# A change to a kernel

A Trainium2 kernel in Tile for eight cores. Each change is traced through the code before it is run; then its result is given, and at the end why.

## The inputs

From the reference program:

~~~python
kernel_name = 'mk_prb_d1_jaxref_r8_53a8ca'
_drawn_inputs = setup_float32
def setup_float32(seed: int=0):
    np.random.seed(seed)
    _w = jnp.asarray
    def _L0_attn_setup():
        import math
        import jax, jax.numpy as jnp
        import numpy as np
        B, T, C, H = (1, 512, 128, 16)
        HD = C // H
        def get_slopes(n):
            def pow2(n):
                start = 2 ** (-2 ** (-(math.log2(n) - 3)))
                return [start * start ** i for i in range(n)]
            if math.log2(n).is_integer():
                return pow2(n)
            cp2 = 2 ** math.floor(math.log2(n))
            return pow2(cp2) + get_slopes(2 * cp2)[0::2][:n - cp2]
        key = jax.random.key(0)
        ks = jax.random.split(key, 5)
        x = jax.random.normal(ks[0], (B, T, C), dtype=jnp.float32)
        mk = lambda k: 0.02 * jax.random.normal(k, (C, C), dtype=jnp.float32)
        return {'x': x, 'Wq': mk(ks[1]), 'bq': jnp.zeros((C,), jnp.float32), 'Wk': mk(ks[2]), 'bk': jnp.zeros((C,), jnp.float32), 'Wv': mk(ks[3]), 'bv': jnp.zeros((C,), jnp.float32), 'Wo': 0.02 / math.sqrt(24) * jax.random.normal(ks[4], (C, C), dtype=jnp.float32), 'bo': jnp.zeros((C,), jnp.float32)}
    _L0_attn_in = _L0_attn_setup()
    def _L0_ffn_setup():
        import jax, jax.numpy as jnp
        import numpy as np
        D_MODEL = 128
        HIDDEN = 512
        NUM_EXPERTS = 8
        TOP_K = 2
        DEPTH = 12
        DEPTH_SCALE = 1.0 / np.sqrt(DEPTH)
        key = jax.random.key(0)
        k_x, k_r, k_g, k_u, k_d = jax.random.split(key, 5)
        s_in = 1.0 / np.sqrt(D_MODEL)
        s_hid = 1.0 / np.sqrt(HIDDEN)
        return {'x': jax.random.normal(k_x, (2, 256, D_MODEL), dtype=jnp.float32), 'Wr': jax.random.normal(k_r, (D_MODEL, NUM_EXPERTS), dtype=jnp.float32) * s_in, 'Wg': jax.random.normal(k_g, (NUM_EXPERTS, D_MODEL, HIDDEN), dtype=jnp.float32) * s_in, 'Wu': jax.random.normal(k_u, (NUM_EXPERTS, D_MODEL, HIDDEN), dtype=jnp.float32) * s_in, 'Wd': jax.random.normal(k_d, (NUM_EXPERTS, HIDDEN, D_MODEL), dtype=jnp.float32) * s_hid}
    _L0_ffn_in = _L0_ffn_setup()
    _d = {'L0_attn_x': _L0_attn_in['x'], 'L0_attn_Wq': _L0_attn_in['Wq'], 'L0_attn_bq': _L0_attn_in['bq'], 'L0_attn_Wk': _L0_attn_in['Wk'], 'L0_attn_bk': _L0_attn_in['bk'], 'L0_attn_Wv': _L0_attn_in['Wv'], 'L0_attn_bv': _L0_attn_in['bv'], 'L0_attn_Wo': _L0_attn_in['Wo'], 'L0_attn_bo': _L0_attn_in['bo'], 'L0_ffn_Wr': _L0_ffn_in['Wr'], 'L0_ffn_Wg': _L0_ffn_in['Wg'], 'L0_ffn_Wu': _L0_ffn_in['Wu'], 'L0_ffn_Wd': _L0_ffn_in['Wd']}
    _x0 = _d['L0_attn_x']
    _d['L0_attn_x'] = jax.random.normal(jax.random.fold_in(jax.random.key(0), 1), (4, 1024, 128), dtype=_x0.dtype)
    del _x0
    return _d
def setup_float32(seed=0):
    import zlib
    import numpy as np
    out = dict(_drawn_inputs(seed))
    spreads = {'L0_attn_bq': (0.0, 0.8),
     'L0_attn_bk': (0.0, 0.8),
     'L0_attn_bv': (0.0, 0.8),
     'L0_attn_bo': (0.0, 0.1)}
    factors = {'L0_attn_Wq': 8.0, 'L0_attn_Wk': 8.0, 'L0_attn_Wv': 8.0, 'L0_attn_Wo': 8.0}
    for name, (base, spread) in spreads.items():
        noise = np.random.default_rng([zlib.crc32(name.encode()), seed]).standard_normal(out[name].shape)
        drawn = base * np.exp(spread * noise) if base else spread * noise
        out[name] = jnp.asarray(drawn.astype(out[name].dtype))
    for name, factor in factors.items():
        out[name] = (out[name] * factor).astype(out[name].dtype)
    return out
def setup_inputs():
    return {k: jnp.asarray(v).astype(jnp.bfloat16) for k, v in setup_float32(0).items()}
~~~

## The kernel

This version passes the check below.

~~~python
import math
import ml_dtypes
import numpy as np
import concourse.bass as bass
from concourse import mybir
BF = mybir.dt.bfloat16
F32 = mybir.dt.float32
U32 = mybir.dt.uint32
AF = mybir.ActivationFunctionType
ALU = mybir.AluOpType
AX = mybir.AxisListType
NH = 16
HD = 8
SC = 1.0 / math.sqrt(8.0)
CAP = 192
HC = CAP // 2
NBF = ml_dtypes.bfloat16
def input_shard_spec():
    return {"L0_attn_x": (("core_a", "core_b"), None, None)}
def _f32cols(a):
    a = np.ascontiguousarray(a.astype(np.float32))
    return a.view(np.uint16).view(NBF)
def _consts():
    slopes = np.array([2.0 ** (-0.5 * (i + 1)) for i in range(NH)], np.float64) * math.sqrt(8.0)
    s_hi = slopes.astype(NBF)
    s_mid = (slopes - s_hi.astype(np.float64)).astype(NBF)
    cc = np.zeros((4, 1024 + 512), NBF)
    k = np.arange(1024)
    q = 2 * np.arange(512)
    for o, v in ((0, k), (1024, q)):
        cc[0, o : o + len(v)] = 1.0
        cc[1, o : o + len(v)] = (v // 8) * 8 - 1024
        cc[2, o : o + len(v)] = v % 8 + 1
        cc[3, o : o + len(v)] = 1.0
    lw = np.zeros((3, 2, 2, 8, 16), NBF)
    for h in range(8):
        for g in range(2):
            a, b = s_hi[8 * g + h], s_mid[8 * g + h]
            lw[0, 1, g, h, 8:10] = 1.0
            lw[1, 1, g, h, 10:12] = 1.0
            lw[2, 1, g, h, 12:14] = 1.0
            lw[2, 0, g, h, 8:12] = np.array([a, b, a, b])
            lw[0:2, 0, g, h, 12] = -a
    hx = np.zeros((128, 8, 128), NBF)
    for h in range(8):
        hx[16 * h : 16 * h + 16, h] = 1.0
    st = np.zeros((128, CAP + 256), NBF)
    st[:, 0:CAP] = np.arange(CAP)[None, :]
    o = CAP
    st[:, o : o + 128] = (np.arange(128)[:, None] < np.arange(128)[None, :]).astype(np.float32)
    st[:, o + 128 : o + 256] = 1.0
    s2 = np.zeros((128, 8 + 8 + 32), np.float32)
    s2[:, 0:8] = np.arange(8)[None, :]
    s2[:, 8:16] = np.arange(8)[None, :] * CAP
    dyn = np.zeros((2, 128, 64 + 4), NBF)
    for hb in range(2):
        p = np.arange(128)[:, None]
        c = np.arange(64)[None, :]
        dyn[hb, :, 0:64] = np.where(p <= 2 * c + hb, 0.0, -30000.0)
        dyn[hb, :, 64:68] = _f32cols(np.tile(np.array([[1.0 - hb, float(hb)]]), (128, 1)))
    return cc, lw, hx, np.eye(128).astype(NBF), st, s2, dyn
def kernel(tc, ins, outs):
    nc = tc.nc
    x = ins["L0_attn_x"]
    out = outs[0]
    cc_np, lw_np, hx_np, id_np, st_np, s2_np, dyn_np = _consts()
    lw_d = nc.inline_tensor(lw_np, name="lw_const")
    hx_d = nc.inline_tensor(hx_np, name="hx_const")
    id_d = nc.inline_tensor(id_np, name="id_const")
    cc_d = nc.inline_tensor(cc_np, name="cc_const")
    st_d = nc.inline_tensor(st_np, name="st_const")
    s2_d = nc.inline_tensor(s2_np, name="s2_const")
    dyn_d = nc.inline_tensor(dyn_np, name="dyn_const")
    ydr = tc.dram_tile([8 * CAP, 128], BF, name="ydr")
    with (
        tc.sbuf_pool(name="cst", bufs=1) as cst,
        tc.sbuf_pool(name="wk", bufs=4) as wk,
        tc.psum_pool(name="ps", bufs=1) as ps,
    ):
        nc.scalar.preload_act_table_set("natural_log_exp_and_others")
        x_sb = cst.tile([128, 2, 4, 128], BF, name="x_sb")
        xv = x[0].rearrange("(a p i) c -> p a i c", a=2, i=4)
        nc.sync.dma_start(out=x_sb[:, 0], in_=xv[:, 0])
        nc.scalar.dma_start(out=x_sb[:, 1], in_=xv[:, 1])
        warm = cst.tile([128, 512], BF, name="warm")
        wk_p = cst.tile([128, 2, 8, 16], BF, name="wk_p")
        wq_p = cst.tile([128, 2, 2, 8, 16], BF, name="wq_p")
        lw = cst.tile([4, 2, 2, 8, 16], BF, name="lw")
        epsb = cst.tile([128, 1], F32, name="epsb")
        va = [cst.tile([128, 4, 16, 10], BF, name=f"va{a}") for a in range(2)]
        ph = [cst.tile([128, 16, 128], BF, name=f"ph{k}") for k in range(2)]
        nc.vector.memset(warm[:], 0.0)
        nc.vector.memset(lw[0:1], 0.0)
        nc.vector.memset(epsb[:], 1e-5)
        nc.vector.memset(wk_p[:], 0.0)
        nc.vector.memset(wq_p[:], 0.0)
        for a in range(2):
            nc.gpsimd.memset(va[a][:, :, :, 8:9], 1.0)
        for k in range(2):
            nc.vector.memset(ph[k][:, :, 0:64], 0.0)
        wps = ps.tile([128, 512], F32, name="wps", tag="gu", bufs=4)
        for _ in range(8):
            nc.tensor.matmul(wps[:], warm[:, 0:128], warm[:], start=True, stop=True)
        wqkv = cst.tile([128, 3, 128], BF, name="wqkv")
        cc = cst.tile([4, cc_np.shape[1]], BF, name="cc")
        ident_t = cst.tile([128, 128], BF, name="ident_t")
        ident = ident_t[:]
        hx = cst.tile([128, 8, 128], BF, name="hx")
        nc.sync.dma_start(out=lw[1:4], in_=lw_d[:, :, :, :, :])
        nc.sync.dma_start(out=cc[:], in_=cc_d[:, :])
        for n, k in enumerate(("bq", "bk")):
            nc.scalar.dma_start(out=lw[0:1, n, :, :, 0:8], in_=ins["L0_attn_" + k][:].rearrange("(o g h d) -> o g h d", o=1, g=2, h=8), allow_slow_non_contiguous=True)
        nc.sync.dma_start(out=ident, in_=id_d[:, :])
        nc.scalar.dma_start(out=wqkv[:, 1, :], in_=ins["L0_attn_Wk"][:, :])
        nc.sync.dma_start(out=wqkv[:, 0, :], in_=ins["L0_attn_Wq"][:, :])
        nc.scalar.dma_start(out=hx[:], in_=hx_d[:, :, :])
        nc.sync.dma_start(out=wqkv[:, 2, :], in_=ins["L0_attn_Wv"][:, :])
        pid = nc.gpsimd.partition_id()
        dyn = cst.tile([128, 68], BF, name="dyn")
        nc.gpsimd.dma_start(out=dyn[:], in_=dyn_d[bass.ds(pid % 2, 1), :, :].rearrange("o p f -> p (o f)"))
        cmask = dyn[:, 0:64]
        sel = dyn[:, 64:68].bitcast(F32)
        st = cst.tile([128, st_np.shape[1]], BF, name="st")
        nc.sync.dma_start(out=st[:], in_=st_d[:, :])
        iota = st[:, 0:CAP]
        tri = st[:, CAP : 128 + CAP]
        ones = st[:, 128 + CAP : 256 + CAP]
        one_row = st[0:1, 128 + CAP : 129 + CAP]
        wr = cst.tile([128, 8], BF, name="wr")
        nc.sync.dma_start(out=wr[:], in_=ins["L0_ffn_Wr"][:, :])
        s2 = cst.tile([128, s2_np.shape[1]], F32, name="s2")
        nc.sync.dma_start(out=s2[:], in_=s2_d[:, :])
        iota8 = s2[:, 0:8]
        ecap = s2[:, 8:16]
        wg = cst.tile([128, 8, 512], BF, name="wg")
        wu = cst.tile([128, 8, 512], BF, name="wu")
        wd = cst.tile([128, 8, 4, 128], BF, name="wd")
        bvr = cst.tile([1, 128], BF, name="bvr")
        nc.sync.dma_start(out=bvr[:], in_=ins["L0_attn_bv"][:].rearrange("(o c) -> o c", o=1))
        xq_res = cst.tile([128, 4, 128], BF, name="xq_res")
        x2 = x[0].rearrange("(t p two) c -> two p t c", two=2, p=128)
        wo = cst.tile([128, 128], BF, name="wo")
        bo = cst.tile([128, 128], BF, name="bo")
        gv = ins["L0_ffn_Wg"][:, :, :].rearrange("e p f -> p e f")
        uv = ins["L0_ffn_Wu"][:, :, :].rearrange("e p f -> p e f")
        dv = ins["L0_ffn_Wd"][:, :, :].rearrange("e (k p) c -> p e k c", p=128)
        for e in range(0, 8, 2):
            nc.sync.dma_start(out=wg[:, e : e + 2, :], in_=gv[:, e : e + 2, :])
            nc.sync.dma_start(out=wu[:, e : e + 2, :], in_=uv[:, e : e + 2, :])
            if e == 0:
                nc.sync.dma_start(out=wo[:], in_=ins["L0_attn_Wo"][:, :])
            for ee in (e, e + 1):
                nc.sync.dma_start(out=wd[:, ee], in_=dv[:, ee])
            if e == 0:
                nc.sync.dma_start(out=bo[:], in_=ins["L0_attn_bo"][:].rearrange("(o c) -> o c", o=1).broadcast_to([128, 128]))
        nc.gpsimd.tensor_copy(wk_p[:, :, :, 0:8], wqkv[:, 1, :].rearrange("p (g h d) -> p g h d", g=2, h=8))
        for par in range(2):
            nc.gpsimd.tensor_scalar_mul(wq_p[:, par, :, :, 0:8], wqkv[:, 0, :].rearrange("p (g h d) -> p g h d", g=2, h=8), sel[:, par : par + 1])
        nc.gpsimd.dma_start(out=xq_res[:], in_=x2[bass.ds(pid % 2, 1)].rearrange("o p t c -> (o p) t c"))
        stats = cst.tile([128, 8, 6], F32, name="stats")
        mv = [cst.tile([128, 4, 2], F32, name=f"mv{a}") for a in range(2)]
        rstd = [cst.tile([128, 4], F32, name=f"rstd{a}") for a in range(2)]
        lnv = [cst.tile([128, 4], F32, name=f"lnv{a}") for a in range(2)]
        xn = cst.tile([128, 8, 128], BF, name="xn")
        xT = [cst.tile([128, 512], BF, name=f"xT{a}") for a in range(2)]
        kT = [cst.tile([128, 2, 512], BF, name=f"kT{a}") for a in range(2)]
        qs = [cst.tile([128, 2, 256], BF, name=f"qs{a}") for a in range(2)]
        qpad = [[cst.tile([128, 8, 128], BF, name=f"qpad{g}_{t}") for t in range(4)] for g in range(2)]
        xq = cst.tile([128, 512], BF, name="xq")
        xq0 = cst.tile([128, 512], BF, name="xq0")
        kps, qps = [], []
        def consts(a):
            kp = [ps.tile([128, 512], F32, name="kp", tag="s", bufs=3) for _ in range(2)]
            kps.append(kp)
            qp = ps.tile([128, 2, 256], F32, name="qp", tag="gu", bufs=4)
            qps.append(qp)
            for g in range(2):
                nc.tensor.matmul(qp[:, g, :], lw[:, 0, g].rearrange("o h d -> o (h d)"), cc[:, 1024 + 256 * a : 1280 + 256 * a], start=(g == 0), stop=False, skip_group_check=True)
            for g in range(2):
                nc.tensor.matmul(kp[g][:], lw[:, 1, g].rearrange("o h d -> o (h d)"), cc[:, 512 * a : 512 * a + 512], start=True, stop=False, skip_group_check=True)
        last_exp = [None]
        def norm(a):
            for i in range(4):
                nc.vector.bn_stats(stats[:, 4 * a + i, :], x_sb[:, a, i, :])
            for i in range(4):
                nc.vector.bn_aggr(mv[a][:, i, :], stats[:, 4 * a + i, :])
            nc.scalar.activation(lnv[a][:], mv[a][:, :, 1], AF.Ln, bias=epsb[:])
            last_exp[0] = nc.scalar.activation(rstd[a][:], lnv[a][:], AF.Exp, scale=-0.5)
        def project(a):
            xT_ps = ps.tile([128, 4, 128], BF, name="xT_ps", tag="o" if a == 0 else "gu", bufs=1 if a == 0 else 4)
            for i in range(4):
                nc.vector.tensor_scalar(xn[:, 4 * a + i, :], x_sb[:, a, i, :], mv[a][:, i, 0:1], rstd[a][:, i : i + 1], ALU.subtract, ALU.mult)
                nc.tensor.transpose(xT_ps[:, i, :], xn[:, 4 * a + i, :], ident)
            nc.vector.tensor_copy(xT[a][:].rearrange("c (p i) -> c i p", i=4), xT_ps[:])
            ev = xT[a][:].rearrange("p (j two) -> p two j", two=2)
            for g in range(2):
                for par in range(2):
                    nc.tensor.matmul(qps[a][:, g, :], wq_p[:, par, g].rearrange("p h d -> p (h d)"), ev[:, par, :], start=False, stop=(par == 1), skip_group_check=True)
            for g in range(2):
                nc.tensor.matmul(kps[a][g][:], wk_p[:, g].rearrange("p h d -> p (h d)"), xT[a][:], start=False, stop=True, skip_group_check=True)
            nc.vector.tensor_copy(qs[a][:], qps[a][:])
            for g in range(2):
                nc.scalar.copy(kT[a][:, g, :], kps[a][g][:])
            vp = ps.tile([128, 4, 128], F32, name="vp", tag="gu", bufs=4)
            for i in range(4):
                nc.tensor.matmul(vp[:, i, :], xT[a][:, 128 * i : 128 * i + 128], wqkv[:, 2, :], start=True, stop=True)
            nc.scalar.copy(va[a][:, :, :, 0:8], vp[:].rearrange("p i (h d) -> p i h d", d=8))
        def pad(eng, g, t):
            q = qs[t // 2][:, g, 128 * (t % 2) : 128 * (t % 2) + 128]
            eng.tensor_tensor(qpad[g][t][:], q.rearrange("p (o q) -> p o q", o=1).broadcast_to([128, 8, 128]), hx[:], ALU.mult)
        norm(0)
        norm(1)
        with tc.issue_after(last_exp[0].ins):
            nc.scalar.preload_act_table_set("exp_and_others")
        consts(0)
        project(0)
        for g in range(2):
            pad(nc.vector, g, 1)
        for g in range(2):
            pad(nc.vector, g, 0)
        consts(1)
        project(1)
        for t in (3, 2):
            for g in range(2):
                pad(nc.gpsimd, g, t)
        def own():
            for a in range(2):
                ev = xT[a][:].rearrange("p (j two) -> p two j", two=2)
                sl = slice(256 * a, 256 * a + 256)
                nc.vector.tensor_scalar_mul(xq0[:, sl], ev[:, 0, :], sel[:, 0:1])
                nc.vector.scalar_tensor_tensor(xq[:, sl], ev[:, 1, :], sel[:, 1:2], xq0[:, sl], ALU.mult, ALU.add)
        bvc = cst.tile([128, 1], F32, name="bvc")
        resid = cst.tile([128, 4, 128], F32, name="resid")
        lg = cst.tile([128, 4, 8], F32, name="lg")
        mx = cst.tile([128, 4, 8], F32, name="mx")
        ix = cst.tile([128, 4, 8], U32, name="ix")
        ixf = cst.tile([128, 4, 2], F32, name="ixf")
        oh = cst.tile([128, 4, 2, 8], F32, name="oh")
        sm = cst.tile([128, 4, 8], BF, name="sm")
        base = cst.tile([128, 4, 8], F32, name="base")
        posm = cst.tile([128, 4, 8], F32, name="posm")
        slot = cst.tile([128, 4, 2], F32, name="slot")
        sidx = cst.tile([128, 4, 2], U32, name="sidx")
        ww = cst.tile([128, 4, 2], F32, name="ww")
        mo = [None] * 4
        xn_own = cst.tile([128, 4, 128], BF, name="xn_own")
        pm = cst.tile([128, 8, 4, CAP], BF, name="pm")
        xg = cst.tile([128, 8, CAP], BF, name="xg")
        yg = cst.tile([128, 4, 2, 128], BF, name="yg")
        ydv = ydr[:].rearrange("(e j p) c -> e p j c", j=2, p=HC)
        def route1():
            lg_ps = ps.tile([128, 4, 8], F32, name="lg_ps", tag="gu", bufs=4)
            for t in range(4):
                nc.tensor.matmul(lg_ps[:, t, :], xq[:, 128 * t : 128 * t + 128], wr[:], start=True, stop=True)
            xo_ps = ps.tile([128, 4, 128], BF, name="xo_ps", tag="gu", bufs=4)
            for t in range(4):
                nc.tensor.transpose(xo_ps[:, t, :], xq[:, 128 * t : 128 * t + 128], ident)
            nc.vector.tensor_copy(lg[:], lg_ps[:])
            for t in range(4):
                nc.vector.max(mx[:, t, :], lg[:, t, :])
            for t in range(4):
                nc.vector.max_index(ix[:, t, :], mx[:, t, :], lg[:, t, :])
            nc.vector.tensor_copy(ixf[:], ix[:, :, 0:2])
            i8b = iota8.rearrange("p (a b e) -> p a b e", a=1, b=1).broadcast_to([128, 4, 2, 8])
            ixb = ixf[:].rearrange("p t (k o) -> p t k o", o=1).broadcast_to([128, 4, 2, 8])
            nc.vector.tensor_tensor(oh[:], i8b, ixb, ALU.is_equal)
            nc.vector.tensor_tensor(sm[:], oh[:, :, 0, :], oh[:, :, 1, :], ALU.add)
            nc.vector.tensor_copy(xn_own[:], xo_ps[:])
        def route2():
            cum = ps.tile([128, 4, 8], F32, name="cum", tag="gu", bufs=4)
            for t in range(4):
                nc.tensor.matmul(cum[:, t, :], tri, sm[:, t, :], start=True, stop=(t == 0))
                for t2 in range(t):
                    nc.tensor.matmul(cum[:, t, :], ones, sm[:, t2, :], start=False, stop=(t2 == t - 1))
            nc.vector.scalar_tensor_tensor(posm[:], sm[:], -1024.0, cum[:], ALU.mult, ALU.add)
            nc.vector.tensor_scalar_add(posm[:], posm[:], 1024.0)
            ecb = ecap.rearrange("p (a e) -> p a e", a=1).broadcast_to([128, 4, 8])
            nc.vector.tensor_tensor(base[:], cum[:], ecb, ALU.add)
        dl = cst.tile([128, 4], F32, name="dl")
        ex = cst.tile([128, 4], F32, name="ex")
        dn = cst.tile([128, 4], F32, name="dn")
        def route4():
            nc.vector.tensor_tensor(dl[:], mx[:, :, 1], mx[:, :, 0], ALU.subtract)
        def route5():
            nc.scalar.activation(ex[:], dl[:], AF.Exp)
        bb = base[:].rearrange("p t (k e) -> p t k e", k=1).broadcast_to([128, 4, 2, 8])
        late = [
            lambda: nc.vector.tensor_tensor(oh[:], oh[:], bb, ALU.mult),
            lambda: nc.vector.tensor_scalar_add(dn[:], ex[:], 1.0),
            lambda: nc.vector.tensor_reduce(slot[:], oh[:], AX.X, ALU.add),
            lambda: nc.vector.reciprocal(dn[:], dn[:]),
            lambda: nc.vector.tensor_scalar_min(slot[:], slot[:], float(8 * CAP - 1)),
            lambda: nc.vector.tensor_scalar_mul(ww[:, :, 0], dn[:], float(0.5 / math.sqrt(12.0))),
            lambda: nc.vector.tensor_copy(sidx[:], slot[:]),
            lambda: nc.vector.tensor_tensor(ww[:, :, 1], ww[:, :, 0], ex[:], ALU.mult),
        ]
        def build(e, t):
            (nc.vector if e < 4 else nc.gpsimd).tensor_scalar(pm[:, e, t, :], iota, posm[:, t, e : e + 1], None, ALU.is_equal)
        gps, yps = {}, {}
        def gather(e):
            gp = ps.tile([128, 2, CAP], F32, name="gp", tag="gu", bufs=4)
            for ee in range(2):
                for t in range(4):
                    nc.tensor.matmul(gp[:, ee, :], xn_own[:, t, :], pm[:, e + ee, t, :], start=(t == 0), stop=(t == 3))
            gps[e] = gp
        def gather2(e):
            nc.vector.tensor_copy(xg[:, e : e + 2, :], gps.pop(e)[:])
        hs, gus, sgs = {}, {}, {}
        def chunk_mm(e, m):
            gu = ps.tile([128, 2, CAP], F32, name="gu", tag="gu", bufs=4)
            nc.tensor.matmul(gu[:, 0, :], wg[:, e, 128 * m : 128 * m + 128], xg[:, e, :], start=True, stop=True)
            nc.tensor.matmul(gu[:, 1, :], wu[:, e, 128 * m : 128 * m + 128], xg[:, e, :], start=True, stop=True)
            gus[(e, m)] = gu
        def chunk_act(e, m):
            gu = gus.pop((e, m))
            th = wk.tile([128, CAP], BF, name="th", tag="th", bufs=4)
            nc.scalar.activation(th[:], gu[:, 0, :], AF.Tanh, scale=0.5)
            sg = wk.tile([128, CAP], BF, name="sg", tag="sg", bufs=4)
            nc.vector.scalar_tensor_tensor(sg[:], th[:], 1.0, gu[:, 0, :], ALU.add, ALU.mult)
            sgs[(e, m)] = (sg, gu)
        def chunk_mul(e, m):
            sg, gu = sgs.pop((e, m))
            hh = wk.tile([128, CAP], BF, name="hh", tag="hh", bufs=10)
            nc.vector.tensor_tensor(hh[:], sg[:], gu[:, 1, :], ALU.mult)
            hs[(e, m)] = hh
        def down(e):
            yp = ps.tile([HC, 2, 128], F32, name="yp", tag="gu", bufs=4)
            for j in range(2):
                for m in range(4):
                    nc.tensor.matmul(yp[:, j, :], hs[(e, m)][:, HC * j : HC * j + HC], wd[:, e, m, :], start=(m == 0), stop=(m == 3))
            yps[e] = yp
        def down2(e):
            yp = yps.pop(e)
            ys = wk.tile([HC, 2, 128], BF, name="ys", tag="ys", bufs=3)
            nc.scalar.copy(ys[:], yp[:])
            nc.sync.dma_start(out=ydv[e], in_=ys[:])
        order = [1, 0, 3, 2]
        last_t = order[-1]
        def fetch():
            for t in order:
                for k in range(2):
                    nc.gpsimd.indirect_dma_start(out=yg[:, t, k, :], out_offset=None, in_=ydr[:, :], in_offset=bass.IndirectOffsetOnAxis(ap=sidx[:, t, k : k + 1], axis=0))
        fs = {}
        evs = [cst.tile([128, 8, 128], BF, name=f"every{t}") for t in range(4)]
        fins = [cst.tile([128, 128], BF, name=f"fin{t}") for t in range(4)]
        ov = out.rearrange("b (t p two) c -> t p b (two c)", two=2, p=128)
        def send(t):
            with tc.collective(replica_groups=[list(range(8))], shared_outs=[evs[t][:]], sems=1) as c:
                (recv,) = c.sems
                c.remote_dma_broadcast_einops(evs[t][:], fins[t][:], remote_sem=recv, repeat="R p f -> S p R f")
                c.wait_inc(recv, 16, acquire=[evs[t][:]])
            nc.sync.dma_start(out=ov[t], in_=evs[t][:].rearrange("p (b two) c -> p b (two c)", two=2))
        ul = []
        for t in order:
            us = [("d", 2 * t, g, hh) for g in range(2) for hh in range(2)] + [("h", 2 * t + 1, g, None) for g in range(2)]
            us += [("f", i, g, hh) for i in range(2 * t) for g in range(2) for hh in range(2)]
            for n, u in enumerate(us):
                ul.append((t, n == 0, n == len(us) - 1) + u)
        cm = cmask.rearrange("p (o c) -> p o c", o=1)
        st_s, st_p, st_o = {}, {}, {}
        def emit_s(n):
            t, first, last, kind, i, g, hh = ul[n]
            s = ps.tile([128, 512], F32, name="s", tag="s", bufs=3)
            st_s[n] = s
            kt = kT[i // 4][:, g, 128 * (i % 4) : 128 * (i % 4) + 128]
            if kind == "h":
                nc.tensor.matmul(s[:], kt, qpad[g][t][:, :, 64:128], start=True, stop=False)
                nc.tensor.matmul(s[:], ident, cm.broadcast_to([128, 8, 64]), start=False, stop=True)
            else:
                if kind == "d":
                    nc.tensor.matmul(s[:].rearrange("p (h q) -> p h q", h=4)[:, :, 0:64], ident, cm.broadcast_to([128, 4, 64]), start=True, stop=False, skip_group_check=True)
                nc.tensor.matmul(s[:], kt, qpad[g][t][:, 4 * hh : 4 * hh + 4, :], start=(kind == "f"), stop=True, skip_group_check=True)
        def emit_exp(n):
            t, first, last, kind, i, g, hh = ul[n]
            s = st_s.pop(n)
            if kind == "h":
                p = ph[(t + g) % 2] if False else ph[t % 2][:, 8 * g : 8 * g + 8, :]
                nc.scalar.activation(p[:, :, 64:128], s[:].rearrange("p (h q) -> p h q", h=8), AF.Exp, scale=SC)
            else:
                p = wk.tile([128, 4, 128], BF, name="p", tag="p", bufs=8)
                nc.scalar.activation(p[:], s[:].rearrange("p (h q) -> p h q", h=4), AF.Exp, scale=SC)
            st_p[n] = p
        def emit_pv(n):
            t, first, last, kind, i, g, hh = ul[n]
            if first:
                st_o[t] = ps.tile([128, 16, 9], F32, name="o", tag="o")
            o = st_o[t]
            p = st_p.pop(n)
            for h in range(8 if kind == "h" else 4):
                hd = 8 * g + h if kind == "h" else 8 * g + 4 * hh + h
                nc.tensor.matmul(o[:, hd, :], p[:, h, :], va[i // 4][:, i % 4, hd, 0:9], start=(first and h == 0), stop=True, skip_group_check=True)
        fin_q = []
        def finish(t):
            o = st_o.pop(t)
            rec = wk.tile([128, 16, 1], F32, name="rec", tag="rec", bufs=2)
            nc.vector.reciprocal(rec[:], o[:, :, 8:9])
            on = wk.tile([128, 16, 8], BF, name="on", tag="on", bufs=2)
            nc.vector.tensor_tensor(on[:], o[:, :, 0:8], rec[:].broadcast_to([128, 16, 8]), ALU.mult)
            box = {}
            def f1():
                oT_ps = ps.tile([128, 128], BF, name="oT_ps", tag="gu", bufs=4)
                nc.tensor.transpose(oT_ps[:], on[:].rearrange("p h d -> p (h d)"), ident)
                oT = wk.tile([128, 128], BF, name="oT", tag="oT", bufs=2)
                nc.vector.tensor_scalar_add(oT[:], oT_ps[:], bvc[:])
                box["oT"] = oT
            def f2():
                f_ps = ps.tile([128, 128], F32, name="f_ps", tag="gu", bufs=4)
                nc.tensor.matmul(f_ps[:], box["oT"][:], wo[:], start=True, stop=True)
                if t != last_t:
                    fs[t] = cst.tile([128, 128], F32, name=f"fs{t}")
                    nc.vector.tensor_tensor(fs[t][:], f_ps[:], resid[:, t, :], ALU.add)
                else:
                    fs[t] = f_ps
            fin_q.extend([f1, f2])
            return f1, f2
        def combine(t):
            a = cst.tile([128, 128], F32, name=f"mo{t}")
            base_t = fs[t][:] if t != last_t else resid[:, t, :]
            nc.vector.scalar_tensor_tensor(a[:], yg[:, t, 0, :], ww[:, t, 0:1], base_t, ALU.mult, ALU.add)
            if t != last_t:
                nc.vector.scalar_tensor_tensor(fins[t][:], yg[:, t, 1, :], ww[:, t, 1:2], a[:], ALU.mult, ALU.add)
                send(t)
            else:
                nc.vector.scalar_tensor_tensor(a[:], yg[:, t, 1, :], ww[:, t, 1:2], a[:], ALU.mult, ALU.add)
                mo[t] = a
        n_units = len(ul)
        FIRST = 13
        slot_of = []
        for c in range(32):
            slot_of.append(FIRST + c)
        by_slot = {}
        def at(n, f):
            by_slot.setdefault(n, []).append(f)
        chunks = {}
        for c in range(32):
            chunks.setdefault(slot_of[c], []).append((c // 4, c % 4))
        for e in range(8):
            at(slot_of[4 * e + 3] + 3, lambda e=e: down(e))
            at(slot_of[4 * e + 3] + 4, lambda e=e: down2(e))
        m_end = slot_of[31] + 4
        at(m_end, fetch)
        for pr in range(1, 4):
            lo, hi = slot_of[8 * (pr - 1)], slot_of[8 * pr] - 6
            items = [(2 * pr + ee, t) for ee in range(2) for t in range(4)]
            if pr >= 2:
                lo, hi = 6, 7
            for q, it in enumerate(items):
                at(lo + q * (hi - lo) // 8, lambda it=it: build(*it))
            at(slot_of[8 * pr] - 5, lambda pr=pr: gather(2 * pr))
            at(slot_of[8 * pr] - 4, lambda pr=pr: gather2(2 * pr))
        combs = order[:-1]
        for q, t in enumerate(combs):
            at(min(n_units - 1, m_end + 18 + 3 * q), lambda t=t: combine(t))
        def misc_pe():
            bvc_ps = ps.tile([128, 1], F32, name="bvc_ps", tag="gu", bufs=4)
            nc.tensor.matmul(bvc_ps[:], bvr[:], one_row, start=True, stop=True)
            nc.vector.tensor_copy(bvc[:], bvc_ps[:])
        for t in range(4):
            nc.gpsimd.tensor_tensor(resid[:, t, :], xq_res[:, t, :], bo[:], ALU.add)
        own()
        at(1, route1)
        at(4, route2)
        at(5, misc_pe)
        for ee in range(2):
            for t in range(4):
                at(4 + (4 * ee + t) // 2, lambda ee=ee, t=t: build(ee, t))
        at(9, lambda: gather(0))
        at(10, lambda: gather2(0))
        at(3, route4)
        at(8, route5)
        for q, f in enumerate(late):
            at(25 + 2 * q, f)
        E = mybir.EngineType
        with tc.manual_schedule(engines={E.PE, E.Activation, E.DVE}):
            pvn = 0
            emit_s(0)
            emit_s(1)
            for n in range(n_units):
                if n + 2 < n_units:
                    emit_s(n + 2)
                while pvn <= n - 2 and not (ul[pvn][1] and pvn > 0 and pvn == n - 2):
                    emit_pv(pvn)
                    if ul[pvn][2]:
                        finish(ul[pvn][0])
                        for q in range(2):
                            at(n + 1 + 2 * q, lambda: fin_q.pop(0)())
                    pvn += 1
                for c in chunks.get(n, []):
                    chunk_mm(*c)
                emit_exp(n)
                for c in chunks.get(n - 1, []):
                    chunk_act(*c)
                for f in by_slot.get(n, []):
                    f()
                for c in chunks.get(n - 1, []):
                    chunk_mul(*c)
            while pvn < n_units:
                emit_pv(pvn)
                pvn += 1
            while fin_q:
                fin_q.pop(0)()
            finish(last_t)
            combine(last_t)
            while fin_q:
                fin_q.pop(0)()
            nc.vector.tensor_tensor(fins[last_t][:], fs[last_t][:], mo[last_t][:], ALU.add)
        send(last_t)
~~~

## The check

Each version is built for the chip and then run in the instruction-level simulator with its race detector on. The run must end, and the outputs must be finite and agree with the reference within bounds. A version can fail by a data race, a semaphore race, a deadlock, NaN or inf, wrong values, a read of memory that it has not written, or a refusal by the build. The simulator fills memory that was never written with NaN and refuses most reads of bytes that still belong to an earlier tile. Tile gives a tile its slot at its first write; tiles of one tag take their slots in the order in which the code first writes them, while other ready work may be reordered; a deadlock over slots is found when the kernel is built. The race detector takes semaphore waits and drains, with what follows from them, as order. Queue order serves between TensorE's matmuls and transposes, except in the row-tile case below; on another engine it does not order a compute instruction's write after an earlier compute instruction's read, whatever the distance. It also counts as data races, when nothing orders them, two engines on one PSUM bank and 32-partition quadrant, reads included; two matmuls from different row tiles of one tiling mode into one bank and quadrant; and two Pool instructions in which different Q7 cores both read or both write the same 16 partitions, the cores being counted from each operand's start partition. A wait on an engine's compute instruction covers its earlier compute instructions. Most reads of SBUF or PSUM bytes last written under another tensor's name are refused, padding included.

## Change 1, to the kernel above

~~~diff
--- before.py
+++ after.py
@@ -99,8 +99,9 @@
         for k in range(2):
             nc.vector.memset(ph[k][:, :, 0:64], 0.0)
         wps = ps.tile([128, 512], F32, name="wps", tag="gu", bufs=4)
-        for _ in range(8):
-            nc.tensor.matmul(wps[:], warm[:, 0:128], warm[:], start=True, stop=True)
+        def keep_warm(k):
+            for _ in range(k):
+                nc.tensor.matmul(wps[:], warm[:, 0:128], warm[:], start=True, stop=True)
         wqkv = cst.tile([128, 3, 128], BF, name="wqkv")
         cc = cst.tile([4, cc_np.shape[1]], BF, name="cc")
         ident_t = cst.tile([128, 128], BF, name="ident_t")
@@ -154,7 +155,7 @@
             if e == 0:
                 nc.sync.dma_start(out=bo[:], in_=ins["L0_attn_bo"][:].rearrange("(o c) -> o c", o=1).broadcast_to([128, 128]))
         nc.gpsimd.tensor_copy(wk_p[:, :, :, 0:8], wqkv[:, 1, :].rearrange("p (g h d) -> p g h d", g=2, h=8))
-        for par in range(2):
+        for par in range(1):
             nc.gpsimd.tensor_scalar_mul(wq_p[:, par, :, :, 0:8], wqkv[:, 0, :].rearrange("p (g h d) -> p g h d", g=2, h=8), sel[:, par : par + 1])
         nc.gpsimd.dma_start(out=xq_res[:], in_=x2[bass.ds(pid % 2, 1)].rearrange("o p t c -> (o p) t c"))
         stats = cst.tile([128, 8, 6], F32, name="stats")
@@ -168,63 +169,56 @@
         qpad = [[cst.tile([128, 8, 128], BF, name=f"qpad{g}_{t}") for t in range(4)] for g in range(2)]
         xq = cst.tile([128, 512], BF, name="xq")
         xq0 = cst.tile([128, 512], BF, name="xq0")
-        kps, qps = [], []
+        kps, qps, xps, vps = {}, {}, {}, {}
         def consts(a):
-            kp = [ps.tile([128, 512], F32, name="kp", tag="s", bufs=3) for _ in range(2)]
-            kps.append(kp)
-            qp = ps.tile([128, 2, 256], F32, name="qp", tag="gu", bufs=4)
-            qps.append(qp)
+            tg = dict(tag="s", bufs=3) if a == 0 else dict(tag="gu", bufs=4)
+            kps[a] = [ps.tile([128, 512], F32, name="kp", **tg) for _ in range(2)]
+            qps[a] = ps.tile([128, 2, 256], F32, name="qp", tag="gu", bufs=4)
             for g in range(2):
-                nc.tensor.matmul(qp[:, g, :], lw[:, 0, g].rearrange("o h d -> o (h d)"), cc[:, 1024 + 256 * a : 1280 + 256 * a], start=(g == 0), stop=False, skip_group_check=True)
+                nc.tensor.matmul(kps[a][g][:], lw[:, 1, g].rearrange("o h d -> o (h d)"), cc[:, 512 * a : 512 * a + 512], start=True, stop=False, skip_group_check=True)
             for g in range(2):
-                nc.tensor.matmul(kp[g][:], lw[:, 1, g].rearrange("o h d -> o (h d)"), cc[:, 512 * a : 512 * a + 512], start=True, stop=False, skip_group_check=True)
-        last_exp = [None]
-        def norm(a):
-            for i in range(4):
+                nc.tensor.matmul(qps[a][:, g, :], lw[:, 0, g].rearrange("o h d -> o (h d)"), cc[:, 1024 + 256 * a : 1280 + 256 * a], start=(g == 0), stop=False, skip_group_check=True)
+        def bn(a, lo, hi):
+            for i in range(lo, hi):
                 nc.vector.bn_stats(stats[:, 4 * a + i, :], x_sb[:, a, i, :])
+        def aggr(a):
             for i in range(4):
                 nc.vector.bn_aggr(mv[a][:, i, :], stats[:, 4 * a + i, :])
+        def rs(a):
             nc.scalar.activation(lnv[a][:], mv[a][:, :, 1], AF.Ln, bias=epsb[:])
-            last_exp[0] = nc.scalar.activation(rstd[a][:], lnv[a][:], AF.Exp, scale=-0.5)
-        def project(a):
-            xT_ps = ps.tile([128, 4, 128], BF, name="xT_ps", tag="o" if a == 0 else "gu", bufs=1 if a == 0 else 4)
+            return nc.scalar.activation(rstd[a][:], lnv[a][:], AF.Exp, scale=-0.5)
+        def scale_x(a):
             for i in range(4):
                 nc.vector.tensor_scalar(xn[:, 4 * a + i, :], x_sb[:, a, i, :], mv[a][:, i, 0:1], rstd[a][:, i : i + 1], ALU.subtract, ALU.mult)
-                nc.tensor.transpose(xT_ps[:, i, :], xn[:, 4 * a + i, :], ident)
-            nc.vector.tensor_copy(xT[a][:].rearrange("c (p i) -> c i p", i=4), xT_ps[:])
+        def flip(a):
+            xps[a] = ps.tile([128, 4, 128], BF, name="xT_ps", tag="o" if a == 0 else "gu", bufs=1 if a == 0 else 4)
+            for i in range(4):
+                nc.tensor.transpose(xps[a][:, i, :], xn[:, 4 * a + i, :], ident)
+        def flip2(a, cp):
+            cp(xT[a][:].rearrange("c (p i) -> c i p", i=4), xps[a][:])
+        def proj_k(a):
+            for g in range(2):
+                nc.tensor.matmul(kps[a][g][:], wk_p[:, g].rearrange("p h d -> p (h d)"), xT[a][:], start=False, stop=True, skip_group_check=True)
+        def proj_q(a):
             ev = xT[a][:].rearrange("p (j two) -> p two j", two=2)
             for g in range(2):
                 for par in range(2):
                     nc.tensor.matmul(qps[a][:, g, :], wq_p[:, par, g].rearrange("p h d -> p (h d)"), ev[:, par, :], start=False, stop=(par == 1), skip_group_check=True)
-            for g in range(2):
-                nc.tensor.matmul(kps[a][g][:], wk_p[:, g].rearrange("p h d -> p (h d)"), xT[a][:], start=False, stop=True, skip_group_check=True)
+        def proj_v(a):
+            vps[a] = ps.tile([128, 4, 128], F32, name="vp", tag="gu", bufs=4)
+            for i in range(4):
+                nc.tensor.matmul(vps[a][:, i, :], xT[a][:, 128 * i : 128 * i + 128], wqkv[:, 2, :], start=True, stop=True)
+        def evac_k(a, g, cp):
+            cp(kT[a][:, g, :], kps[a][g][:])
+        def evac_q(a):
             nc.vector.tensor_copy(qs[a][:], qps[a][:])
-            for g in range(2):
-                nc.scalar.copy(kT[a][:, g, :], kps[a][g][:])
-            vp = ps.tile([128, 4, 128], F32, name="vp", tag="gu", bufs=4)
-            for i in range(4):
-                nc.tensor.matmul(vp[:, i, :], xT[a][:, 128 * i : 128 * i + 128], wqkv[:, 2, :], start=True, stop=True)
-            nc.scalar.copy(va[a][:, :, :, 0:8], vp[:].rearrange("p i (h d) -> p i h d", d=8))
+        def evac_v(a):
+            nc.scalar.copy(va[a][:, :, :, 0:8], vps[a][:].rearrange("p i (h d) -> p i h d", d=8))
         def pad(eng, g, t):
             q = qs[t // 2][:, g, 128 * (t % 2) : 128 * (t % 2) + 128]
             eng.tensor_tensor(qpad[g][t][:], q.rearrange("p (o q) -> p o q", o=1).broadcast_to([128, 8, 128]), hx[:], ALU.mult)
-        norm(0)
-        norm(1)
-        with tc.issue_after(last_exp[0].ins):
-            nc.scalar.preload_act_table_set("exp_and_others")
-        consts(0)
-        project(0)
-        for g in range(2):
-            pad(nc.vector, g, 1)
-        for g in range(2):
-            pad(nc.vector, g, 0)
-        consts(1)
-        project(1)
-        for t in (3, 2):
-            for g in range(2):
-                pad(nc.gpsimd, g, t)
-        def own():
-            for a in range(2):
+        def own(a):
+            if True:
                 ev = xT[a][:].rearrange("p (j two) -> p two j", two=2)
                 sl = slice(256 * a, 256 * a + 256)
                 nc.vector.tensor_scalar_mul(xq0[:, sl], ev[:, 0, :], sel[:, 0:1])
@@ -424,7 +418,7 @@
                 nc.vector.scalar_tensor_tensor(a[:], yg[:, t, 1, :], ww[:, t, 1:2], a[:], ALU.mult, ALU.add)
                 mo[t] = a
         n_units = len(ul)
-        FIRST = 13
+        FIRST = 17
         slot_of = []
         for c in range(32):
             slot_of.append(FIRST + c)
@@ -443,7 +437,7 @@
             lo, hi = slot_of[8 * (pr - 1)], slot_of[8 * pr] - 6
             items = [(2 * pr + ee, t) for ee in range(2) for t in range(4)]
             if pr >= 2:
-                lo, hi = 6, 7
+                lo, hi = 12, 13
             for q, it in enumerate(items):
                 at(lo + q * (hi - lo) // 8, lambda it=it: build(*it))
             at(slot_of[8 * pr] - 5, lambda pr=pr: gather(2 * pr))
@@ -455,24 +449,67 @@
             bvc_ps = ps.tile([128, 1], F32, name="bvc_ps", tag="gu", bufs=4)
             nc.tensor.matmul(bvc_ps[:], bvr[:], one_row, start=True, stop=True)
             nc.vector.tensor_copy(bvc[:], bvc_ps[:])
-        for t in range(4):
+        at(1, lambda: [nc.gpsimd.tensor_tensor(resid[:, t, :], xq_res[:, t, :], bo[:], ALU.add) for t in range(4)])
+        for t in range(0):
             nc.gpsimd.tensor_tensor(resid[:, t, :], xq_res[:, t, :], bo[:], ALU.add)
-        own()
-        at(1, route1)
-        at(4, route2)
-        at(5, misc_pe)
+        act, dve = nc.scalar.copy, nc.vector.tensor_copy
+        at(0, lambda: scale_x(1))
+        at(1, lambda: own(0))
+        at(2, lambda: flip(1))
+        at(3, lambda: flip2(1, dve))
+        at(4, lambda: own(1))
+        at(5, lambda: pad(nc.vector, 0, 0))
+        at(6, route1)
+        at(6, lambda: pad(nc.vector, 1, 0))
+        at(7, lambda: consts(1))
+        at(8, lambda: proj_k(1))
+        at(9, lambda: evac_k(1, 0, act))
+        at(9, route2)
         for ee in range(2):
             for t in range(4):
-                at(4 + (4 * ee + t) // 2, lambda ee=ee, t=t: build(ee, t))
-        at(9, lambda: gather(0))
-        at(10, lambda: gather2(0))
-        at(3, route4)
-        at(8, route5)
+                at(9 + (4 * ee + t) // 2, lambda ee=ee, t=t: build(ee, t))
+        at(9, route4)
+        at(10, lambda: proj_q(1))
+        at(10, lambda: evac_k(1, 1, act))
+        at(11, lambda: evac_q(1))
+        for t in (3, 2):
+            for g in range(2):
+                at(11, lambda t=t, g=g: pad(nc.gpsimd, g, t))
+        at(11, misc_pe)
+        at(12, lambda: proj_v(1))
+        at(13, lambda: evac_v(1))
+        at(13, route5)
+        at(14, lambda: gather(0))
+        at(15, lambda: gather2(0))
         for q, f in enumerate(late):
-            at(25 + 2 * q, f)
+            at(30 + 2 * q, f)
         E = mybir.EngineType
         with tc.manual_schedule(engines={E.PE, E.Activation, E.DVE}):
             pvn = 0
+            keep_warm(8)
+            bn(0, 0, 4)
+            aggr(0)
+            rs(0)
+            consts(0)
+            keep_warm(3)
+            bn(1, 0, 3)
+            scale_x(0)
+            flip(0)
+            flip2(0, act)
+            bn(1, 3, 4)
+            aggr(1)
+            rs(1)
+            nc.scalar.preload_act_table_set("exp_and_others")
+            nc.vector.tensor_scalar_mul(wq_p[:, 1, :, :, 0:8], wqkv[:, 0, :].rearrange("p (g h d) -> p g h d", g=2, h=8), sel[:, 1:2])
+            proj_k(0)
+            evac_k(0, 0, dve)
+            proj_q(0)
+            evac_q(0)
+            evac_k(0, 1, act)
+            proj_v(0)
+            evac_v(0)
+            pad(nc.vector, 0, 1)
+            pad(nc.vector, 1, 1)
             emit_s(0)
             emit_s(1)
             for n in range(n_units):
~~~

### Trace

**Step 1. The hunks, in order.**
- `keep_warm(k)` replaces the immediate eight matmuls into `wps` (tag `gu`).
- `for par in range(1)` leaves the `par=1` half of `wq_p` to a later DVE instruction.
- `norm` and `project` are split. `kps[1]` moves from tag `s` to `gu`, and the `kp` matmuls now precede the `qp` ones.
- `own` takes `a`. The top-level calls `norm`, `project`, `pad` and the `issue_after` block go.
- `FIRST` 13 becomes 17, and the builds for `pr >= 2` move from unit 6 to unit 12.
- The resid adds, `own` and the second half's projection get slots in the unit loop, and `route1`, `route2`, `misc_pe` and `gather(0)` move to later ones. `late` starts at 30.
- A prologue for half 0 opens the manual schedule.

**Step 2. Units.** `order = [1, 0, 3, 2]`. For t=1 there are 4 d + 2 h + 8 f = 14 units, 0..13. For t=0 there are 6, 14..19. For t=3 there are 4+2+24 = 30, 20..49. For t=2 there are 4+2+16 = 22, 50..71. So `n_units` = 72.

**Step 3. Does each first-half operand exist before use?** `emit_s(0)` reads `kT[0]` and `qpad[0][1]`. The prologue writes `kT[0]` by `evac_k(0, 0, dve)` and `evac_k(0, 1, act)`, `qs[0]` by `evac_q(0)`, and then the two `pad(nc.vector, g, 1)`. `va[0]` comes from `evac_v(0)`, and column 8 is still set by the Pool memset. `emit_pv` starts at n=2. The t=0 pads come at 5 and 6, and `emit_s(14)` comes at n=12. All precede.

**Step 4. `wq_p` par 1.** Is it complete when `proj_q(0)` reads it? The memset covers all of it, Pool writes `par=0`, and `nc.vector.tensor_scalar_mul(wq_p[:, 1, ...], ..., sel[:, 1:2])` stands before `proj_q(0)`. The fp32 `[128,1]` scalar with a bf16 stream is legal on DVE; the Trainium skill's Vector page lets a pointer scalar keep its own dtype. All operands start at partition 0, so the quadrant hang does not arise.

**Step 5. Second-half operands.** `scale_x(1)` at 0, `flip(1)` at 2, `flip2(1)` at 3, `consts(1)` at 7, `proj_k(1)` at 8, `evac_k` at 9 and 10, `proj_q(1)` at 10, `evac_q(1)` at 11, the Pool pads at 11, `proj_v(1)` at 12, `evac_v(1)` at 13. The first reader of `kT[1]` and `qpad[.][3]` is `emit_s(20)`, at n=18; of `va[1]`, `emit_pv(20)`, after n=21. `own(0)` at 1 and `own(1)` at 4 precede `route1` at 6. Nothing is read early.

**Step 6. Prologue cycle?** PE: warm, consts, warm, flip, `proj_k`, `proj_q`, `proj_v`. ACT: `rs(0)`, `flip2(0)`, `rs(1)`, preload, `evac_k(0,1)`, `evac_v(0)`. DVE: bn, aggr, `scale_x(0)`, `bn(1,3,4)`, `aggr(1)`, `wq_p`, `evac_k(0,0)`, `evac_q`, pads. `flip2(0)` waits for `flip(0)`, which waits for `scale_x(0)`, which waits for `rs(0)`. `rs(1)` waits for `aggr(1)`, which waits for nothing later. Every wait points backward in the written order.

**Step 7. Tags `s` and `o`.** `s` has 3 slots: `kp0`, `kp1`, then `s(0)`. `s(1)` and `s(2)` need the two `kp` freed, and both evacuations are written earlier. After that each `emit_s(n+2)` meets only `s(n)` and `s(n+1)`. `o`: `xT_ps` is last read by `flip2(0)`, before the first `emit_pv`. The deferral for a `first` unit lets `finish` come first, as in `pvn == n - 2`.

**Step 8. Tag `gu`, 4 slots: does an allocation ever need a release written later?**
- `wps` is last touched by `keep_warm(3)`. `qp0` is freed at `evac_q(0)`, `vp0` at `evac_v(0)`.
- n=2: `xT_ps`, freed at 3. n=6: `lg_ps` and `xo_ps`, both read inside `route1`.
- n=7: `kp`, `kp`, `qp` make three live. n=9: `evac_k(1,0)` is registered before `route2`, so `cum` makes three. `cum` is read within `route2`.
- n=10 frees the second `kp`. n=11: `evac_q(1)` is registered before `misc_pe`, so `bvc_ps` is alone.
- n=12 `vp`, freed at 13. n=14 `gp`, freed at 15.

The early part never exceeds three.

**Step 9. `gu` with the moved chunks.** Chunk c allocates at 17+c and is last read by `chunk_mul` at 18+c, so two are live inside `by_slot`. `down(e)` is at 23+4e and `down2` at 24+4e. `gather` is at 20, 28, 36 and `gather2` at 21, 29, 37. The finish pops: unit 13's pv is at n=15, so 16 and 18; unit 19's at 21, so 22 and 24; unit 49's at 51, so 52 and 54.
- n=24: `gu23`, `gu24`, `yp`; `down2(0)` was registered before the pop, so `f_ps` makes three.
- n=28: `down2(1)` runs before `gather(4)`, giving three. n=29: `gu28`, `gp`, `gu29`.
- n=36 repeats 28.

At most four even without those frees. For the last tile `f_ps` stays alone at the end. No slot cycle.

**Step 10. Routing data.** `route2` and the first builds share slot 9, `route2` registered first, so `posm` is ready. The e 0,1 builds run at 9..12 and `gather(0)` at 14. Builds e 2,3 run at 17 and 18, before 20. Builds e 4..7 run at 12, before 28 and 36. `gather2` at 15, 21, 29, 37 precedes chunks at 17, 25, 33, 41. `route4` at 9 follows `mx` at 6. `ex` at 13 precedes its use at 32. `late` ends at 44: `sidx` at 42, `ww` at 44. `m_end` = 52, where `down2(7)` is registered before `fetch`. Combines land at 70, 71 and 71, all inside the loop, with `fs` for t = 1, 0, 3 made by 18, 24, 54. `bvc` at 11 precedes the pop at 16; `resid` at 1 precedes 18.

**Step 11. Accumulation.** Does any `start` clear another group's bits? `kps[1]` now has whole `gu` banks, each with its own `start=True`. In `qp`, g=0 clears the bank and g=1 finds clear bits and overwrites, as the PSUM page of the Trainium skill allows for disjoint columns. `proj_k` and `proj_q` add with `start=False`. Matmuls issued between go to other banks. The sums are unchanged.

**Step 12. Collisions and copies.** `evac_k(0,0,dve)` and `evac_k(0,1,act)` read separate banks. `flip2(0, act)` reads bf16 PSUM on ScalarE, which that page permits in any dtype, and writes strided bf16 in SBUF. Pool gains no PSUM operand.

**Step 13. Activation tables.** The preload now stands after `rs(1)`, so both Ln/Exp pairs run under the first set. Copies between are in every set; Exp and Tanh both belong to `exp_and_others`.

**Step 14. Names.** `kps`, `qps`, `xps`, `vps` are filled by key before reading. The resid lambda has its own `t`, and the pad lambdas bind `t` and `g`. `range(0)` does nothing.

**Step 15. Weighing.** No fault was found. The riskiest new access is `kps[1]` in tag `gu`, three live tiles from n=7 in 4 slots; `evac_k(1, 0, act)` standing before `route2` keeps the count at three. What remains is how `manual_schedule` treats the preload and the earlier DVE and ACT instructions, which the printed lines do not show. A pass is forecast.

Verdict before the run: it passes the check (chance of passing: 84 in 100).

### Result

The version passed the check.

## Why change 1 passed

A near version read memory that it had not written, or went out of bounds:

~~~text
concourse.bass_interp.WorkerFailure: Worker process crashed during simulation: 1 (exit code 1), 2 (exit code 1), 3 (exit code 1), 4 (exit code 1), 5 (exit code 1), 6 (exit code 1), 7 (exit code 1), 8 (exit code 1)
Worker 1 raised RuntimeError: Attempt to read data for sbuf tensor resid_206 (id: 56) accessed memory that's uninitialized
(The other workers' errors are in this exception's `raised`, and on stderr.)
~~~

From that version to this one:

~~~diff
--- before.py
+++ after.py
@@ -450,5 +450,5 @@
             nc.tensor.matmul(bvc_ps[:], bvr[:], one_row, start=True, stop=True)
             nc.vector.tensor_copy(bvc[:], bvc_ps[:])
-        at(20, lambda: [nc.gpsimd.tensor_tensor(resid[:, t, :], xq_res[:, t, :], bo[:], ALU.add) for t in range(4)])
+        at(1, lambda: [nc.gpsimd.tensor_tensor(resid[:, t, :], xq_res[:, t, :], bo[:], ALU.add) for t in range(4)])
         for t in range(0):
             nc.gpsimd.tensor_tensor(resid[:, t, :], xq_res[:, t, :], bo[:], ALU.add)
~~~

The easiest place to break is the move of the `resid` adds from top-level code, ahead of the manual schedule, into a unit slot. The first reader is `f2` for t=1, through `resid[:, t, :]`. Tile 1 has units 0 to 13. `emit_pv(13)` is written at n=15, so the unit loop, right after `finish(1)`, registers its pops with `at(n + 1 + 2 * q, ...)` at 16 (`f1`) and 18 (`f2`).

The line `at(1, lambda: [nc.gpsimd.tensor_tensor(resid[:, t, :], ...) for t in range(4)])` writes all four tiles at n=1. The read at 18 therefore stands after the write in the code, and Tile makes it wait for Pool.

The near version differs only in `at(20, ...)`. There `f2` for t=1 is written at 18, two units before any write of `resid`, so it has no earlier write to wait for. The message names `resid_206` as uninitialized for worker 1; all eight workers crashed, and the other seven errors are not printed. It does not name the reader, but the only read of `resid` written before n=20 is that first `f2`, since the next, `f2` for t=0, is written at 24.

The deciding rule, that a read depends on writes already traced, comes from the language's dependency tracking and the printed order; the simulator's refusal of a read of memory that nothing has written exposes a breach here. In the kernel before the change, the top-level loop over `resid` ran before the unit loop and protected this read.

The trace in hindsight. The forecast was right. Step 10 decided it: "`resid` at 1 precedes 18" is the very order that the near version breaks, and the recount gives pops at 16 and 18. No count or order in the trace is false, though step 7 overstates the deferral: `finish` is called right after its tile's last `emit_pv`, so it comes first in the code with or without it. Step 15 ranked `kps[1]` in tag `gu` as the riskiest access and passed over `resid`, though step 10 had closed it. Its remark on how `manual_schedule` treats the preload rested on unprinted behaviour; the pass settles that doubt for the simulator only, and a chip was not run.

To carry over. When a producer moves from top-level code into a unit slot, compute the unit of its earliest reader, including readers that the unit loop registers after `finish`, and check that the producer's slot comes first in the code.
